# A change to a kernel

A Trainium2 kernel in Tile for eight cores. Each change is traced through the code before it is run; then its result is given, and at the end why.

## The inputs

From the reference program:

~~~python
kernel_name = 'mk_adaln_d1_jaxref_r2_bbaf8e'
~~~

The reference program's inputs, by name, type and shape, before any split over the cores:

~~~text
L0_attn_x: bfloat16 [4, 4096, 512]
L0_attn_w_in: bfloat16 [1024, 512]
L0_attn_b_in: bfloat16 [1024]
L0_attn_w_dt: bfloat16 [512, 512]
L0_attn_b_dt: bfloat16 [512]
L0_attn_A_log: bfloat16 [512, 16]
L0_attn_w_B: bfloat16 [16, 512]
L0_attn_b_B: bfloat16 [16]
L0_attn_w_C: bfloat16 [16, 512]
L0_attn_b_C: bfloat16 [16]
L0_attn_D: bfloat16 [512]
L0_attn_w_out: bfloat16 [512, 512]
L0_attn_b_out: bfloat16 [512]
L0_attn_gamma: bfloat16 [512]
L0_attn_beta: bfloat16 [512]
L0_ffn_Win: bfloat16 [512, 64]
L0_ffn_bin_: bfloat16 [64]
L0_ffn_W1: bfloat16 [64, 16]
L0_ffn_b1: bfloat16 [64, 16]
L0_ffn_W2: bfloat16 [64, 16]
L0_ffn_b2: bfloat16 [64]
L0_ffn_Wout: bfloat16 [64, 512]
L0_ffn_bout: bfloat16 [512]
L0_c: bfloat16 [4, 512]
L0_wmod: bfloat16 [512, 3072]
~~~

## The kernel

This version passes the check below. Parts that the changes do not touch are left out, as marked.

~~~python
import concourse.bass as bass
import concourse.tile as tile
from concourse import mybir
from concourse.libnrt import (
    PhysicalAddress,
    get_dma_mask_from_physical,
    logical_to_physical_core_id,
)
from contextlib import ExitStack
BF = mybir.dt.bfloat16
F32 = mybir.dt.float32
ALU = mybir.AluOpType
AF = mybir.ActivationFunctionType
PSUM = bass.MemoryType.PSUM
POOL = mybir.EngineType.Pool
SP = mybir.EngineType.SP
NOSYNC = mybir.DependencyInfo(mybir.DependencyClass.NoSync, mybir.DependencyReason.DATA)
P = 128
D = 512
KT = 4
N = 16
CH = [512, 1024, 1024, 1024, 512]
BASE = [sum(CH[:i]) for i in range(len(CH))]
NCH = len(CH)
TM = max(CH)
ENG = 8
ENGP = 16
NDA = 5
LA = 4
NC_ = 4
EPS = 1e-5
SQ = 512.0 ** -0.5
def input_shard_spec():
    ab = ("core_a", "core_b")
    return {
        "L0_attn_x": (ab, None, None),
        "L0_c": (ab, None),
        "L0_attn_w_dt": ("hbm", None),
        "L0_attn_b_dt": ("hbm",),
        "L0_attn_A_log": ("hbm", None),
        "L0_attn_D": ("hbm",),
    }
def _pick(mask, n):
    bits = [b for b in range(16) if mask >> b & 1][:n]
    assert len(bits) == n, (mask, n)
    return sum(1 << b for b in bits)
def kernel(tc, ins, outs):
# ... lines 48 to 52 left out
    with es:
        cpool = es.enter_context(tc.tile_pool(name="const", bufs=1))
        gath = [nc.dram_tensor(f"gath{c}", [8, CH[c] // 256, P, D], BF) for c in range(NCH)]
        cdram = [nc.dram_tensor(f"cdram{c}", [N, CH[c]], BF) for c in range(NCH)]
        def const(shape, dt, name):
            return cpool.tile(shape, dt, name=name)
# ... lines 59 to 88 left out
        gts = [const([65, TM // 2], BF, f"gt{i}") for i in range(2)]
        yT = [const([P, 4, CH[c] // 2], BF, f"yT{c}") for c in range(NCH)]
        hTs = [const([P, KT * TM], BF, f"hT{i}") for i in range(2)]
        carry = [const([P, N], F32, f"carry{db}") for db in range(2)]
        hT = [hTs[c % 2][:, 0 : KT * CH[c]].rearrange("p (h k t) -> p h k t", h=2, k=KT) for c in range(NCH)]
        def hcols(c, k, h):
            return hT[c][:, h, k, :] if CH[c] > 512 else hT[c][:, :, k, :]
        xpool = es.enter_context(tc.tile_pool(name="xp", bufs=4))
        lnp = es.enter_context(tc.tile_pool(name="lnp", bufs=1))
        p4 = es.enter_context(tc.tile_pool(name="p4", bufs=4))
        mm = es.enter_context(tc.tile_pool(name="mm", bufs=2, space=PSUM))
        bps = es.enter_context(tc.tile_pool(name="bps", bufs=2, space=PSUM))
        yps = es.enter_context(tc.tile_pool(name="yps", bufs=1, space=PSUM))
        def mmt(shape, dt=F32):
            if R.get("tail"):
                return pmt(shape, dt)
            return mm.tile(shape, dt, name="mm")
        R = {}
        ST = {c: {} for c in range(NCH)}
        def ln_bn(c, nt, part=None):
            st = ST[c]
            if part in (None, 0, "s"):
                st["bn"] = p4.tile([P, 4, 6], F32, name="bn")
                st["mv"] = p4.tile([P, 4, 2], F32, name="bnmv")
# ... lines 113 to 119 left out
            if part in (None, 2, "s"):
                rs = st["rs"] = p4.tile([P, 4], F32, name="rs")
                nc.gpsimd.tensor_scalar(rs[:, 0:nt], mv[:, 0:nt, 1], EPS, None, ALU.add)
                nc.gpsimd.tensor_tensor(rs[:, 0:nt], rs[:, 0:nt], nhalf[:, 0:nt], ALU.pow)
            if part in (None, 3):
                st["xn"] = lnp.tile([P, 4, D], BF, name="xn")
                for i in range(nt):
                    nc.vector.tensor_scalar(st["xn"][:, i, :], st["x"][:, i, :], mv[:, i, 0:1], st["rs"][:, i : i + 1], ALU.subtract, ALU.mult)
        def ln_act(c, nt):
            st = ST[c]
            v = {}
            def tl(n):
                if n not in v:
                    v[n] = p4.tile([P, 4], F32, name=n)
                return v[n]
            def a(i):
                def f():
                    if i == 0:
                        v["junk"] = lnp.tile([P, D], BF, name="junk")
                    nc.scalar.activation(v["junk"][:], st["x"][:, i, :], AF.Identity, accum_out=tl("sm")[:, i : i + 1])
                return f
            def b():
                nc.scalar.activation(tl("nb")[:, 0:nt], tl("sm")[:, 0:nt], AF.Identity, scale=-SQ / 512.0)
            def s(i):
                def f():
                    nc.scalar.activation(v["junk"][:], st["x"][:, i, :], AF.Square, bias=tl("nb")[:, i : i + 1], scale=SQ, accum_out=tl("ss")[:, i : i + 1])
                return f
            def r():
                rs, nm = tl("rs"), tl("nm")
                nc.gpsimd.tensor_scalar(rs[:, 0:nt], tl("ss")[:, 0:nt], EPS, None, ALU.add)
                nc.gpsimd.tensor_tensor(rs[:, 0:nt], rs[:, 0:nt], nhalf[:, 0:nt], ALU.pow)
                nc.gpsimd.tensor_tensor(nm[:, 0:nt], tl("sm")[:, 0:nt], rs[:, 0:nt], ALU.mult)
                nc.gpsimd.tensor_scalar(nm[:, 0:nt], nm[:, 0:nt], -1.0 / 512.0, None, ALU.mult)
            def n(i):
                def f():
                    if i == 0:
                        st["xn"] = lnp.tile([P, 4, D], BF, name="xn")
                    nc.scalar.activation(st["xn"][:, i, :], st["x"][:, i, :], AF.Identity, bias=tl("nm")[:, i : i + 1], scale=tl("rs")[:, i : i + 1])
                return f
            return [a(i) for i in range(nt)], b, [s(i) for i in range(nt)], r, [n(i) for i in range(nt)]
        mk = lambda name, bufs: es.enter_context(tc.tile_pool(name=name, bufs=bufs, reuse_waits="tile"))
# ... lines 161 to 163 left out
        def diag0(hn, q):
            st = ST[0]
            if q == 0:
                st["dg", hn] = pdg.tile([P, 4096], BF, name=f"dg{hn}")[:].rearrange("p (j r e) -> p j r e", j=4, e=8)
            nc.vector.tensor_tensor(
                st["dg", hn][:, q], masks[1][:], st["bt"][:, q, hn * 8 : hn * 8 + 8].unsqueeze(1).to_broadcast([P, P, 8]), ALU.mult
            )
        ENGS = {mybir.EngineType.PE, mybir.EngineType.Activation, mybir.EngineType.DVE, POOL, SP}
        rr = {"i": 0}
        def pmt(shape, dt=F32):
            rr["i"] += 1
            pool, name = ((mm, "mm"), (bps, "b"), (mm, "mm"), (bps, "b"), (yps, "y"))[rr["i"] % 5]
            return pool.tile(shape, dt, name=name)
        def mod_cols(w, off, i, eng, pt):
            for m in range(4):
                for k in range(KT):
                    nc.tensor.matmul(pt[:, m : m + 1], w[:, k, off + m * P : off + (m + 1) * P], cs[:, k : k + 1], start=(k == 0), stop=(k == KT - 1))
            eng(modT[:, i * 4 : i * 4 + 4], pt[:])
        ms = ExitStack()
        ms.enter_context(tc.manual_schedule(engines=ENGS))
        x0 = xpool.tile([P, 4, D], BF, name="x")
        nc.sync.dma_start(out=x0[:], in_=x[0, 0:512, :].rearrange("(i p) d -> p i d", p=P))
        ST[0]["x"] = x0
        with tc.tile_pool(name="setup", bufs=1) as sp:
            def stile(shape, dt, name):
                return sp.tile(shape, dt, name=name)
# ... lines 190 to 212 left out
            nc.sync.dma_start(out=wx[:], in_=g["a_w_in"][0:512, :].rearrange("(t p) d -> p t d", p=P))
            for h_ in (1, 0):
                nc.sync.dma_start(out=wmod[:, :, h_ * D : (h_ + 1) * D], in_=g["wmod"][:, h_ * D : (h_ + 1) * D].rearrange("(t p) d -> p t d", p=P))
            nc.sync.dma_start(out=wxz[:, 0:2, :], in_=g["a_w_in"][bass.ds(half * 256, 256), :].rearrange("(t p) d -> p t d", p=P))
            nc.sync.dma_start(out=wxz[:, 2:4, :], in_=g["a_w_in"][bass.ds(half * 256 + 512, 256), :].rearrange("(t p) d -> p t d", p=P))
# ... lines 218 to 251 left out
            for k in range(KT):
# ... lines 253 to 256 left out
                if k % 2 == 0:
                    nc.scalar.activation(o_, i_, AF.Identity, bias=modT[:, k : k + 1], scale=ca1[:, k : k + 1])
                else:
                    nc.vector.tensor_scalar(o_, i_, ca1[:, k : k + 1], modT[:, k : k + 1], ALU.mult, ALU.add)
            pt = pmt([P, 4])
# ... lines 262 to 267 left out
            nc.vector.tensor_tensor(bBC[:], pt[0:32, 2:3], bCb[:], ALU.add)
            nc.gpsimd.tensor_copy(bX[:], bxzb[:, 0:2])
            nc.gpsimd.tensor_copy(bZ[:], bxzb[:, 2:4])
            nc.gpsimd.tensor_scalar(bZh[:], bZ[:], 0.5, None, ALU.mult)
            nc.gpsimd.tensor_copy(Df[:], Db[:])
            for db in range(2):
                nc.gpsimd.tensor_scalar(diagD[:, db, :], ident[:], Df[:, db : db + 1], None, ALU.mult)
            ptc = pmt([32, 512])
            for k in range(KT):
                nc.tensor.matmul(ptc[:], wT[:, k, 768:800], hcols(0, k, 0), start=(k == 0), stop=(k == KT - 1))
            nc.vector.tensor_scalar(cT[:, 0:512], ptc[:], bBC[:], None, ALU.add)
            nc.gpsimd.dma_start(out=cdram[0][:, :], in_=cT[16:32, 0:512])
            def proj0(m, fn, bias, key):
                ST[0][key] = p3.tile([P, TM], BF, name=key[0])
                pt = pmt([P, 512])
                for k in range(KT):
                    nc.tensor.matmul(pt[:], wT[:, k, m * P : (m + 1) * P], hcols(0, k, 0), start=(k == 0), stop=(k == KT - 1))
                if fn is None:
                    nc.vector.tensor_scalar(ST[0][key][:, 0:512], pt[:], bias, None, ALU.add)
                else:
                    nc.scalar.activation(ST[0][key][:, 0:512], pt[:], fn, bias=bias)
            proj0(4, AF.Softplus, bDT[:, 0:1], ("dt", 0))
            pt = pmt([P, 4, N], BF)
            for j in range(4):
                nc.tensor.transpose(pt[:, j, :], cT[0:16, j:512:4], ident[0:16, 0:16])
            ST[0]["bt"] = p2.tile([P, 8, N], BF, name="bt")
            nc.vector.tensor_copy(ST[0]["bt"][:, 0:4], pt[:])
            proj0(5, AF.Softplus, bDT[:, 1:2], ("dt", 1))
            for k in range(KT):
                pt = pmt([P, D], BF)
                for t in range(4):
                    nc.tensor.transpose(pt[:, t * P : (t + 1) * P], wxz[:, t, k * P : (k + 1) * P], ident[:])
                nc.vector.tensor_copy(wT[:, k, 0:512], pt[:])
                if k < 2:
                    diag0(0, k)
            proj0(0, None, bX[:, 0:1], ("xs", 0))
            nc.vector.tensor_tensor(u0[:], ST[0]["dt", 0][:, 0:512], ST[0]["xs", 0][:, 0:512], ALU.mult)
            pt = pmt([P, 4, P], BF)
            for j in range(4):
                nc.tensor.transpose(pt[:, j, :], u0[:, j:512:4], ident[:])
            diag0(0, 2)
            ST[0]["ut", 0] = p3.tile([P, 8, P], BF, name="ut")
            nc.vector.tensor_copy(ST[0]["ut", 0][:, 0:4], pt[:])
            diag0(0, 3)
        p1 = mk("p1", 1)
        pda = mk("pda", NDA)
        p6 = mk("p6", NC_)
        ph = mk("ph", 4)
        cc = es.enter_context(
            tc.collective(
                replica_groups=[list(range(8))],
                shared_outs=[t[:] for t in yT] + [t[:] for t in hTs] + [t[:, :, :, :] for t in gath],
                sems=3 * NCH,
            )
        )
        def late_setup(lp):
            def lt(shape, dt, name):
                return lp.tile(shape, dt, name=name)
            work = []
            onesf = lt([P, P], F32, "onesf")
            onesb = lt([P, P], BF, "onesb")
            wm = {}
            sm = {}
            def c0():
                nc.gpsimd.memset(onesb[:], 1.0)
                for q in range(2):
                    nc.gpsimd.tensor_copy(masks[2][q * 64 : (q + 1) * 64, :, :], ident[q * 64 : (q + 1) * 64, q * 64 : (q + 1) * 64].unsqueeze(2).to_broadcast([64, 64, 8]))
            def c1():
                nc.gpsimd.memset(onesf[:], 1.0)
                nc.gpsimd.memset(nmean[:], -1.0 / 512.0)
                nc.gpsimd.memset(mcol[:], 1.0 / 512.0)
                nc.gpsimd.memset(mcol2[:, 0:1], -1.0 / 512.0)
                nc.gpsimd.memset(mcol2[:, 1:2], -SQ / 512.0)
                nc.gpsimd.memset(e0[:], 0.0)
                nc.gpsimd.memset(e0[0:1, :], 1.0)
                for gt in gts:
                    nc.gpsimd.memset(gt[64:65, :], 1.0)
            work.append((10, c0))
            work.append((26, c1))
            def small(name, shape, src):
                sm[name] = lt(shape, BF, name)
                nc.sync.dma_start(out=sm[name][:], in_=src)
            def ldm(i):
                wm[i] = xpool.tile([P, KT, D], BF, name="x")
                nc.sync.dma_start(out=wm[i][:], in_=g["wmod"][:, i * D : (i + 1) * D].rearrange("(t p) d -> p t d", p=P))
            def loads():
                load_own(1)
                ldm(2)
            def loads2():
                ldm(3)
                small("w1", [64, N], g["f_W1"][:, :])
                small("w2", [64, N], g["f_W2"][:, :])
                sm["wo"] = lt([P, KT, D], BF, "wo")
                nc.sync.dma_start(out=sm["wo"][:], in_=g["a_w_out"][:, :].rearrange("(t p) d -> p t d", p=P))
                small("gam", [P, 4], g["a_gamma"][:].rearrange("(t p) -> p t", p=P))
                small("bet", [P, 4], g["a_beta"][:].rearrange("(t p) -> p t", p=P))
                small("boutB", [P, D], g["a_b_out"][:].partition_broadcast(P))
                small("win", [P, KT, 64], g["f_Win"][:, :].rearrange("(t p) m -> p t m", p=P))
                small("b1b", [P, 8], g["f_b1"][:, :].flatten().rearrange("(g p) -> p g", p=P))
                small("b2b", [64, 1], g["f_b2"][:].unsqueeze(1))
                small("binb", [64, 1], g["f_bin_"][:].unsqueeze(1))
                sm["woxr"] = lt([65, D], BF, "woxr")
                nc.sync.dma_start(out=sm["woxr"][0:64, :], in_=g["f_Wout"][:, :])
                nc.sync.dma_start(out=sm["woxr"][64:65, :], in_=g["f_bout"][:].unsqueeze(0))
                load_own(0)
            work.append((-2, loads))
            work.append((-1, loads2))
            def mods(i):
                def f():
                    mod_cols(wm[i], 0, i, nc.scalar.copy, mmt([P, 4]))
                    if i < 4:
                        ldm(i + 2)
                return f
            def clamp(src, dst):
                s = lt([P, 4], F32, "cls")
                m = lt([P, 4], F32, "clm")
                nc.vector.tensor_scalar(s[:], src, 0.0, 2.0, ALU.is_ge, ALU.mult)
                nc.vector.scalar_tensor_tensor(m[:], src, -1.0, src, ALU.mult, ALU.max)
                nc.vector.tensor_scalar(m[:], m[:], 0.25, None, ALU.max)
                nc.vector.scalar_tensor_tensor(dst, s[:], -1.0, m[:], ALU.add, ALU.mult)
            def rows(col):
                dgf = lt([P, 4, P], BF, "dgf")
                pt = mmt([P, D])
                for k in range(KT):
                    nc.vector.tensor_scalar(dgf[:, k, :], ident[:], col[:, k : k + 1], None, ALU.mult)
                    nc.tensor.matmul(pt[:, k * P : (k + 1) * P], onesb[:], dgf[:, k, :], start=True, stop=True)
                return pt
            def wo_tr(k):
                def f():
                    pt = mmt([P, D])
                    for t in range(4):
                        nc.tensor.matmul(pt[:], sm["wo"][:, t, k * P : (k + 1) * P], nmean[:], start=(t == 0), stop=False)
                    for t in range(4):
                        nc.tensor.matmul(pt[:, t * P : (t + 1) * P], sm["wo"][:, t, k * P : (k + 1) * P], ident[:], start=False, stop=(t == 3))
                    nc.scalar.copy(woT[:, k, :], pt[:])
                return f
# ... lines 404 to 406 left out
            def bo():
                mu = lt([P, 1], F32, "mu")
                jk = lnp.tile([P, D], BF, name="junk")
                nc.scalar.activation(jk[:], sm["boutB"][:], AF.Identity, scale=-1.0 / 512.0, accum_out=mu[:])
                nc.scalar.activation(boutR[:], sm["boutB"][:], AF.Identity, bias=mu[:])
            work.append((29, bo))
            lv = {}
            def ga():
                gac = lt([P, 4], F32, "gac")
                clamp(modT[:, 8:12], gac[:])
                gg = lt([P, 4], F32, "gg")
                nc.vector.tensor_tensor(gg[:], gac[:], sm["gam"][:], ALU.mult)
                nc.vector.tensor_tensor(Btc[:], gac[:], sm["bet"][:], ALU.mult)
                lv["G"] = rows(gg)
            def ga2():
                nc.scalar.copy(Gm[:], lv.pop("G")[:])
# ... lines 423 to 427 left out
            def gb():
                gbc = lt([P, 4], F32, "gbc")
                clamp(modT[:, 20:24], gbc[:])
                lv["g"] = rows(gbc)
            def gb2():
                lv["w"] = lt([65, D], F32, "woxf")
                nc.vector.tensor_tensor(lv["w"][:], sm["woxr"][:], lv.pop("g")[0:65, :], ALU.mult)
                lv["t"] = rows(Btc)
            def gb3():
                woxf = lv["w"]
                nc.vector.tensor_tensor(woxf[64:65, :], woxf[64:65, :], lv.pop("t")[64:65, :], ALU.add)
                nc.scalar.copy(wox[:], woxf[:])
# ... lines 440 to 442 left out
            def wi():
                cb1 = lt([P, 4], F32, "cb1")
                nc.vector.tensor_scalar(cb1[:], modT[:, 16:20], 1.0, None, ALU.add)
                sbb = lt([P, 4], BF, "sbb")
                nc.vector.tensor_copy(sbb[:], modT[:, 12:16])
                wf = lt([P, KT, 64], F32, "wf")
                for k in range(KT):
                    nc.vector.tensor_scalar(wf[:, k, :], sm["win"][:, k, :], cb1[:, k : k + 1], None, ALU.mult)
                pt = mmt([64, 1])
                for k in range(KT):
                    nc.tensor.matmul(pt[:], sm["win"][:, k, :], sbb[:, k : k + 1], start=(k == 0), stop=(k == KT - 1))
                lv["sb"], lv["wf"] = pt, wf
            def wi2():
                wf = lv["wf"]
                nc.vector.tensor_tensor(sbias[:], lv.pop("sb")[:], sm["binb"][:], ALU.add)
                pt = mmt([P, 64])
                for k in range(KT):
                    nc.tensor.matmul(pt[:], onesf[:], wf[:, k, :], start=(k == 0), stop=(k == KT - 1))
                lv["wm"] = pt
            def wi3():
                pt, wf = lv.pop("wm"), lv["wf"]
                wm_ = lt([P, 64], F32, "wmean")
                nc.vector.tensor_scalar(wm_[:], pt[:], 1.0 / 512.0, None, ALU.mult)
                nc.vector.tensor_tensor(winc[:, :, 0:64], wf[:], wm_[:].unsqueeze(1).to_broadcast([P, KT, 64]), ALU.subtract)
                nc.vector.memset(winc[:, :, 64:65], 1.0 / 512.0)
# ... lines 468 to 471 left out
            def e12():
                m64 = ident[0:64, 0:64].unsqueeze(2).to_broadcast([64, 64, N])
                nc.gpsimd.tensor_tensor(E1[:].rearrange("m g (a i) -> m (g a) i", i=N), m64, sm["w1"][:].unsqueeze(1).to_broadcast([64, 64, N]), ALU.mult)
            def e12a():
                m64 = ident[0:64, 0:64].unsqueeze(2).to_broadcast([64, 64, N])
                E2 = lt([64, 8, P], BF, "E2")
                nc.gpsimd.tensor_tensor(E2[:].rearrange("m g (a i) -> m (g a) i", i=N), m64, sm["w2"][:].unsqueeze(1).to_broadcast([64, 64, N]), ALU.mult)
                st_e["E2"] = E2
            def e12b():
                E2 = st_e["E2"]
                pt = mmt([P, 8, 64], BF)
                for q in range(8):
                    nc.tensor.transpose(pt[:, q, :], E2[:, q, :], ident[0:64, 0:64])
                nc.scalar.copy(W2b[:], pt[:])
                nc.gpsimd.tensor_copy(b1c[:], sm["b1b"][:])
                nc.gpsimd.tensor_copy(b2c[:], sm["b2b"][:])
# ... lines 488 to 491 left out
        def arms(engines):
            for arm in tc.SwitchCoreId(engines, n=512):
                lg = arm.logical
                me = lg % 8
                base = lg - me
                node = arm.node_id_4
                def target(r, n=ENG):
                    ph = logical_to_physical_core_id(base + r, node, trn_type="TRN2")
                    pa = PhysicalAddress.from_phys(ph, node_id=node)
                    m = get_dma_mask_from_physical(int(arm) % 128, ph)
                    return dict(pid=pa.pnc, routing_id=arm.pa.rid, dma_engine_mask=_pick(m, n))
                yield me, target
        def load_own(c):
            if c >= NCH:
                return
            nt = CH[c] // 256
            t = xpool.tile([P, 4, D], BF, name="x")
            nc.sync.dma_start(
                out=t[:, 0:nt, :], in_=x[0, bass.ds(half * (CH[c] // 2) + BASE[c], CH[c] // 2), :].rearrange("(i p) d -> p i d", p=P)
            )
            ST[c]["x"] = t
        NS = 32 * NCH
        sched = {}
        def at(slot, f):
            sched.setdefault(slot, []).append(f)
        def planA12(c, o, bn=False):
# ... lines 518 to 520 left out
            if bn:
                at(o, lambda: ln_bn(c, nt, 0))
                at(o + 1, lambda: ln_bn(c, nt, 1))
                at(o + 2, lambda: ln_bn(c, nt, 2))
                at(o + 5, lambda: ln_bn(c, nt, 3))
                t0 = o + 6
            else:
                fa, fb, fsq, fr, fn = ln_act(c, nt)
                for i in range(nt):
# ... lines 530 to 533 left out
                at(o + 4, fr)
                t0 = o + 10
            def tr(k):
                def f():
                    if k == 0:
                        st["hres"] = p3.tile([P, KT * TM // 2], BF, name="hres")[:, 0 : KT * th].rearrange("p (k t) -> p k t", k=KT)
                    pt = mmt([P, th], BF)
                    for i in range(nt):
                        nc.tensor.transpose(pt[:, i * P : (i + 1) * P], st["xn"][:, i, k * P : (k + 1) * P], ident[:])
                    nc.scalar.activation(st["hres"][:, k, :], pt[:], AF.Identity, bias=modT[:, k : k + 1], scale=ca1[:, k : k + 1])
                return f
            for k in range(KT):
                at(t0 + (k if bn else 2 * (k // 2)), tr(k))
            def send():
                for me, target in arms([POOL]):
                    dst = hT[c][:, me % 2, :, :]
                    cc.remote_dma(dst, st["hres"], remote_sem=cc.sems[2 * NCH + c], **target(me ^ 1, ENGP))
                    cc.remote_dma(dst, st["hres"], remote_sem=cc.sems[2 * NCH + c], **target(me, ENGP))
                cc.wait_inc(cc.sems[2 * NCH + c], 2 * ENGP, acquire=[hT[c]])
            at(t0 + 3, send)
        def partsA3(c):
            st = ST[c]
            T = CH[c]
            J = T // P
            nh = T // 512
            def bc(h):
                def f():
                    if h == 0:
                        st["cT"] = p1.tile([32, TM], BF, name="cT")
                    cT = st["cT"]
                    pt = mmt([32, 512])
                    for k in range(KT):
                        nc.tensor.matmul(pt[:], wT[:, k, 768:800], hcols(c, k, h), start=(k == 0), stop=(k == KT - 1))
                    nc.scalar.activation(cT[:, h * 512 : (h + 1) * 512], pt[:], AF.Identity, bias=bBC[:])
                    if h == nh - 1:
                        nc.sync.dma_start(out=cdram[c][:, :], in_=cT[16:32, 0:T])
                return f
            def btr():
                pt = mmt([P, J, N], BF)
                for j in range(J):
                    nc.tensor.transpose(pt[:, j, :], st["cT"][0:16, j:T:J], ident[0:16, 0:16])
                bt = p2.tile([P, 8, N], BF, name="bt")
                st["btp"] = pt
                st["bt"] = bt
            def btr2():
                nc.scalar.copy(st["bt"][:, 0:J], st.pop("btp")[:])
            def proj(m, h):
                db, kind = m % 2, m // 2
                key = (("xs", "zs", "dt")[kind], db)
                def f():
                    if h == 0:
                        st[key] = p3.tile([P, TM], BF, name=key[0])
                    pt = mmt([P, 512])
                    for k in range(KT):
                        nc.tensor.matmul(pt[:], wT[:, k, m * P : (m + 1) * P], hcols(c, k, h), start=(k == 0), stop=(k == KT - 1))
                    fn = (AF.Identity, AF.Silu, AF.Softplus)[kind]
                    return nc.scalar.activation(st[key][:, h * 512 : (h + 1) * 512], pt[:], fn, bias=(bX, bZ, bDT)[kind][:, db : db + 1])
                return f
            def dtx(db):
                def f():
                    u = p1.tile([P, TM], BF, name="u")
                    nc.vector.tensor_tensor(u[:, 0:T], st["dt", db][:, 0:T], st["xs", db][:, 0:T], ALU.mult)
                    st["u"] = u
                def f2():
                    u = st["u"]
                    pt = mmt([P, J, P], BF)
                    for j in range(J):
                        nc.tensor.transpose(pt[:, j, :], u[:, j:T:J], ident[:])
                    ut = p3.tile([P, 8, P], BF, name="ut")
                    nc.scalar.copy(ut[:, 0:J], pt[:])
                    st["ut", db] = ut
                return f, f2
            def diag(hn, q):
                def f():
                    if q == 0:
                        st["dg", hn] = pdg.tile([P, 4096], BF, name=f"dg{hn}")[:].rearrange("p (j r e) -> p j r e", j=J, e=8)
                    jj = J // 4
                    rg = P * 512 // T
                    (nc.gpsimd if hn == 1 and q < 2 and c > 1 else nc.vector).tensor_tensor(
                        st["dg", hn][:, q * jj : (q + 1) * jj],
                        masks[T // 512][:].unsqueeze(1).to_broadcast([P, jj, rg, 8]),
                        st["bt"][:, q * jj : (q + 1) * jj, hn * 8 : hn * 8 + 8].unsqueeze(2).to_broadcast([P, jj, rg, 8]),
                        ALU.mult,
                    )
                return f
            return bc, (btr, btr2), proj, dtx, diag, nh
        hold = {"on": False, "q": []}
        def emit_exp(f):
            if hold["on"]:
                hold["q"].append(f)
            else:
                f()
        def planA3(c, o):
            bc, btr, proj, dtx, diag, nh = partsA3(c)
            for h in range(nh):
                at(o + (14 if c == 1 else 16) + 2 * h, bc(h))
            for f in btr:
                at(o + (17 if c == 1 else 20), f)
            for h in range(nh):
                at(o + 17 + 2 * h, proj(0, h))
                at(o + 20 + h, proj(1, h))
            def on():
                hold["on"] = True
            def off():
                hold["on"] = False
                for f in hold["q"]:
                    f()
                hold["q"].clear()
            def group(ms_, first):
                grp = [proj(m, h) for m in ms_ for h in range(nh)]
                at(first, on)
                for i, f in enumerate(grp):
                    at(first + (i + 1) // 2, f)
                at(first + len(grp) // 2, off)
            if c == 1:
                group((4, 5), o + 22)
            else:
                group((4, 5) if c + 1 < NCH else (4, 5, 2, 3), o + 23)
            if c + 1 < NCH:
                group((2, 3), o + (40 if c == 1 else 35))
            for db in range(2):
                f1, f2 = dtx(db)
                at(o + 26 + 2 * db, f1)
                at(o + 27 + 2 * db, f2)
            for q in range(4):
                at(o + 25 + q, diag(0, q))
                at(o + 32 + (2 * q if q < 2 and c > 1 else q), diag(1, q))
        STEADY = dict(
            w=9, mn=7, pre=(9, 11, 13, 15), r1=16, d1=18, x1=(19, 20, 21, 22), s0=25, s0b=28, sT=29,
            ffn=(30, 30, 31, 31, 32, 32, 33, 33), g=34, fin=(37, 38, 39, 40), send=41, out=(46, 47, 48, 49),
        )
        FIRST = dict(STEADY, pre=(11, 13))
        LAST3 = dict(
            w=8, mn=6, pre=(8, 9, 11, 13), r1=14, d1=15, x1=(16, 17, 18, 19), s0=20, s0b=22, sT=23,
            ffn=(24, 24, 25, 25, 26, 26, 27, 27), g=28, fin=(29, 30, 31, 32), send=33, out=(38, 39, 40, 41),
        )
        LAST2 = dict(
            w=7, mn=4, pre=(8, 9, 10, 11), r1=12, d1=13, x1=(14, 14, 15, 15), s0=16, s0b=19, sT=20,
            ffn=(20, 20, 21, 21, 22, 22, 23, 23), g=24, fin=(25, 26, 27, 28), send=None,
        )
        TAIL = dict(
            w=0, mn=-2, pre=(1, 2), r1=4, d1=5, x1=(6, 7, 8, 9), s0=10, s0b=12, sT=13,
            ffn=(14, 14, 15, 15, 16, 16, 17, 17), g=18, fin=(19, 20),
        )
        def planC(c, o, S, tail=False):
            st = ST[c]
            th = CH[c] // 2
            nt = th // P
            def wait():
                cc.wait_inc(cc.sems[c], 2 * ENGP, acquire=[yT[c][:]], block_collective=True)
            at(o + S["w"], wait)
            def means():
                pt = mmt([P, 4, 2])
                for i in range(nt):
                    for k in range(KT):
                        nc.tensor.matmul(pt[:, i, :], st["hres"][:, k, i * P : (i + 1) * P], mcol2[:], start=(k == 0), stop=(k == KT - 1))
                st["mn"] = p4.tile([P, 4, 2], F32, name="mn1")
                nc.scalar.copy(st["mn"][:, 0:nt], pt[:, 0:nt])
            at(o + S["mn"], means)
            def pre(i):
                def f():
                    if i == 0:
                        st["yG"] = R["pc"].tile([P, 4, D], BF, name="yG")
                        st["ss"] = p4.tile([P, 4], F32, name="ss2")
                    pt = mmt([P, D])
                    nc.tensor.matmul(pt[:], e0[:], boutR[:], start=True, stop=False)
                    for k in range(KT):
                        nc.tensor.matmul(pt[:, k * P : (k + 1) * P], st["hres"][:, k, i * P : (i + 1) * P], ident[:], start=False, stop=False)
                    for k in range(KT):
                        nc.tensor.matmul(pt[:], yT[c][:, k, i * P : (i + 1) * P], woT[:, k, :], start=False, stop=(k == KT - 1))
                    junk = lnp.tile([P, D], BF, name="junk")
                    ac = dict(scale=SQ, accum_out=st["ss"][:, i : i + 1])
                    if tail:
                        st["pre", i] = pt
                        nc.scalar.activation(junk[:], pt[:], AF.Square, bias=st["mn"][:, i, 1:2], **ac)
                    else:
                        nc.scalar.activation(st["yG"][:, i, :], pt[:], AF.Identity, bias=st["mn"][:, i, 0:1])
                        nc.scalar.activation(junk[:], st["yG"][:, i, :], AF.Square, **ac)
                def f2():
                    if tail:
                        nc.vector.scalar_tensor_tensor(st["yG"][:, i, :], st.pop(("pre", i))[:], st["mn"][:, i, 0:1], Gm[:], ALU.add, ALU.mult)
                    else:
                        nc.vector.tensor_tensor(st["yG"][:, i, :], st["yG"][:, i, :], Gm[:], ALU.mult)
                return f, f2
            for i in range(nt):
                f1, f2 = pre(i)
                at(o + S["pre"][i], f1)
                at(o + S["pre"][i] + (1 if tail else 2), f2)
            def r1():
                rs = p4.tile([P, 4], F32, name="rs1")
                nc.gpsimd.tensor_scalar(rs[:, 0:nt], st["ss"][:, 0:nt], EPS, None, ALU.add)
                nc.gpsimd.tensor_tensor(rs[:, 0:nt], rs[:, 0:nt], nhalf[:, 0:nt], ALU.pow)
                st["rs1"] = rs
            def d1():
                st["dg1"] = R["pc"].tile([P, 4, P], BF, name="dg1")
                for i in range(nt):
                    nc.scalar.activation(st["dg1"][:, i, :], ident[:], AF.Identity, scale=st["rs1"][:, i : i + 1])
            at(o + S["r1"], r1)
            at(o + S["d1"], d1)
            def x1(k):
                def f():
                    if k == 0:
                        st["x1T"] = R["pc"].tile([P, KT, TM // 2], BF, name="x1T")
                        st["sq"] = R["pc"].tile([P, KT, TM // 2], BF, name="sq")
                    pt = mmt([P, th])
                    for i in range(nt):
                        ob = pt[:, i * P : (i + 1) * P]
                        nc.tensor.matmul(ob, st["yG"][:, i, k * P : (k + 1) * P], st["dg1"][:, i, :], start=True, stop=False)
                        nc.tensor.matmul(ob, st["x"][:, i, k * P : (k + 1) * P], ident[:], start=False, stop=True)
                    nc.scalar.activation(st["x1T"][:, k, 0:th], pt[:], AF.Identity, bias=Btc[:, k : k + 1])
                    if tail:
                        nc.vector.tensor_tensor(st["sq"][:, k, 0:th], st["x1T"][:, k, 0:th], st["x1T"][:, k, 0:th], ALU.mult)
                    else:
                        nc.scalar.activation(st["sq"][:, k, 0:th], pt[:], AF.Square, bias=Btc[:, k : k + 1])
                return f
            for k in range(KT):
                at(o + S["x1"][k], x1(k))
            def s0a():
                pt = mmt([P, 4, 66])
                for i in range(nt):
                    for k in range(KT):
                        nc.tensor.matmul(pt[:, i, 0:65], st["x1T"][:, k, i * P : (i + 1) * P], winc[:, k, :], start=(k == 0), stop=(k == KT - 1))
                    for k in range(KT):
                        nc.tensor.matmul(pt[:, i, 65:66], st["sq"][:, k, i * P : (i + 1) * P], mcol[:], start=(k == 0), stop=(k == KT - 1))
                st["ps"] = pt
            def s0a2():
                pt = st.pop("ps")
                s = R["pc"].tile([P, 4, 64], BF, name="s0")
                mv = p4.tile([P, 4, 2], F32, name="mv")
                if tail:
                    nc.vector.tensor_copy(mv[:, 0:nt], pt[:, 0:nt, 64:66])
                    nc.scalar.copy(s[:, 0:nt], pt[:, 0:nt, 0:64])
                else:
                    nc.scalar.copy(mv[:, 0:nt], pt[:, 0:nt, 64:66])
                    nc.scalar.copy(s[:, 0:nt], pt[:, 0:nt, 0:64])
                rs = p4.tile([P, 4], F32, name="rs2")
                ve = nc.vector if tail else nc.gpsimd
                ve.tensor_tensor(rs[:, 0:nt], mv[:, 0:nt, 0], mv[:, 0:nt, 0], ALU.mult)
                ve.tensor_tensor(rs[:, 0:nt], mv[:, 0:nt, 1], rs[:, 0:nt], ALU.subtract)
                ve.tensor_scalar(rs[:, 0:nt], rs[:, 0:nt], 0.0, EPS, ALU.max, ALU.add)
                nc.gpsimd.tensor_tensor(rs[:, 0:nt], rs[:, 0:nt], nhalf[:, 0:nt], ALU.pow)
                st["s0"], st["rs2"] = s, rs
            def s0b():
                st["dg2"] = R["pc"].tile([P, 4, P], BF, name="dg2")
                for i in range(nt):
                    nc.vector.tensor_scalar(st["dg2"][:, i, :], ident[:], st["rs2"][:, i : i + 1], None, ALU.mult)
            def sT():
                pt = mmt([64, th])
                for i in range(nt):
                    nc.tensor.matmul(pt[:, i * P : (i + 1) * P], st["s0"][:, i, :], st["dg2"][:, i, :], start=True, stop=True)
                st["s"] = R["pc"].tile([64, TM // 2], BF, name="s")
                nc.scalar.activation(st["s"][:, 0:th], pt[:], AF.Identity, bias=sbias[:])
            at(o + S["s0"], s0a)
            at(o + S["s0"], s0a2)
            at(o + S["s0b"], s0b)
            at(o + S["sT"], sT)
            def ffn(q):
                def f():
                    if q == 0:
                        st["rl", 0] = R["pc"].tile([P, KT, TM // 2], BF, name="x1T")
                        st["rl", 1] = R["pc"].tile([P, KT, TM // 2], BF, name="sq")
                    pt = mmt([P, th])
                    nc.tensor.matmul(pt[:], E1[:, q, :], st["s"][:, 0:th], start=True, stop=True)
                    if tail and q % 2:
                        nc.vector.tensor_scalar(st["rl", q // 4][:, q % 4, 0:th], pt[:], b1c[:, q : q + 1], 0.0, ALU.add, ALU.max)
                    else:
                        nc.scalar.activation(st["rl", q // 4][:, q % 4, 0:th], pt[:], AF.Relu, bias=b1c[:, q : q + 1])
                return f
            for q in range(8):
                at(o + S["ffn"][q], ffn(q))
            def gacc():
                pt = mmt([64, th])
                for q in range(8):
                    nc.tensor.matmul(pt[:], W2b[:, q, :], st["rl", q // 4][:, q % 4, 0:th], start=(q == 0), stop=(q == 7))
                nc.scalar.activation(gts[c % 2][0:64, 0:th], pt[:], AF.Identity, bias=b2c[:])
            at(o + S["g"], gacc)
            def fin(i):
                def f():
                    if i == 0:
                        st["o"] = R["pc"].tile([P, 4, D], BF, name="x1T")
                    pt = mmt([P, D])
                    nc.tensor.matmul(pt[:], st["dg1"][:, i, :], st["yG"][:, i, :], start=True, stop=False)
                    nc.tensor.matmul(pt[:], ident[:], st["x"][:, i, :], start=False, stop=False)
                    nc.tensor.matmul(pt[:], gts[c % 2][:, i * P : (i + 1) * P], wox[:], start=False, stop=True)
                    if tail and i % 2 == 0:
                        nc.vector.tensor_copy(st["o"][:, i, :], pt[:])
                    else:
                        nc.scalar.copy(st["o"][:, i, :], pt[:])
                    if tail:
                        send(i, i + 1, cc.sems[NCH + c] if i == 0 else cc.sems[2 * NCH])
                return f
            def gsend():
                sem = cc.sems[NCH + c]
                for me, target in arms([POOL]):
                    cc.remote_dma(gath[c][me, :, :, :].rearrange("i p d -> p i d"), st["o"][:, 0:nt, :], remote_sem=sem, **target(0))
            def piece(b_):
                def f():
                    for me, target in arms([POOL, SP]):
                        if me == 0:
                            if b_ == 0:
                                cc.wait_inc(cc.sems[NCH + c], 8 * ENG, acquire=[gath[c][:, :, :, :]])
                            nc.sync.dma_start(
                                out=out[b_, BASE[c] : BASE[c] + CH[c], :].rearrange("t d -> (t d)"),
                                in_=gath[c][2 * b_ : 2 * b_ + 2, :, :, :].rearrange("h i p d -> (h i p d)"),
                            )
                return f
            def send(i0=0, i1=nt, sem=None):
                sem = sem or cc.sems[NCH + c]
                for me, target in arms([POOL, SP]):
                    cc.remote_dma(gath[c][me, i0:i1, :, :].rearrange("i p d -> p i d"), st["o"][:, i0:i1, :], remote_sem=sem, **target(0))
                    if me == 0:
                        cc.wait_inc(sem, 8 * ENG, acquire=[gath[c][:, :, :, :]])
                        for h_ in range(2):
                            t0 = BASE[c] + h_ * th + i0 * P
                            nc.sync.dma_start(
                                out=out[:, t0 : t0 + P, :].rearrange("b t d -> b (t d)"),
                                in_=gath[c][h_::2, i0, :, :].rearrange("b p d -> b (p d)"),
                            )
            for i in range(nt):
                at(o + S["fin"][i], fin(i))
            if S.get("send"):
                at(o + S["send"], gsend)
                for b_ in range(4):
                    at(o + S["out"][b_], piece(b_))
            return [gsend] + [piece(b_) for b_ in range(4)]
        steps = [(c, db, n) for c in range(NCH) for db in range(2) for n in range(N)]
        def emit_b(s):
            if s >= NS:
                return
            c, db, n = steps[s]
            st, T = ST[c], CH[c]
            J, G = T // P, T // 512
            RG = P // G
            bt = bps.tile([P, TM], F32, name="b")
            dg = st["dg", n // 8]
            for e in range(TM // T):
                for j in range(J):
                    for q in range(G):
                        nc.tensor.matmul(
                            bt[:, e * T + q * 512 + j : e * T + q * 512 + 512 : J],
                            st["ut", db][q * RG : (q + 1) * RG, j, :],
                            dg[q * RG : (q + 1) * RG, j, :, (n + e) % 8],
                            start=True,
                            stop=True,
                        )
                R["b", s + e] = bt[:, e * T : (e + 1) * T]
        def next_b(s):
            if s + 1 < NS and CH[steps[s + 1][0]] == TM:
                emit_b(s + 1)
            elif s + 1 < NS and steps[s + 1][1:] == (0, 0):
                emit_b(s + 1)
            if s % 2 == 0 and s + 2 < NS and CH[steps[s + 2][0]] < TM and steps[s + 2][1:] != (0, 0):
                emit_b(s + 2)
        def exp_of(s):
            def f():
                c, db, n = steps[s]
                dA = pda.tile([P, TM], F32, name="dA")
                nc.scalar.activation(dA[:, 0 : CH[c]], ST[c]["dt", db][:, 0 : CH[c]], AF.Exp, scale=negA[:, db, n : n + 1])
                R["dA", s] = dA
            return f
        def emit_c(k):
            if k >= NS // 2:
                return
            c, db, n = steps[2 * k]
            T = CH[c]
            cv = p6.tile([P, 2 * TM], BF, name="C")[:, 0 : 2 * T].rearrange("p (e t) -> p e t", e=2)
            nc.sync.dma_start(out=cv, in_=cdram[c][n : n + 2, :].partition_broadcast(P))
            R["C", k] = cv
        def emit_scan(s):
            c, db, n = steps[s]
            T = CH[c]
            k = s // 2
            if s % 2 == 0:
                R["h", k] = ph.tile([P, 2 * TM], BF, name="h")[:, 0 : 2 * T].rearrange("p (e t) -> p e t", e=2)
            h = R["h", k]
            nc.vector.tensor_tensor_scan(
                h[:, n % 2, :], R.pop(("dA", s))[:, 0:T], R.pop(("b", s)), carry[db][:, n : n + 1] if c else 0.0, ALU.mult, ALU.add
            )
            if s % 2 == 1:
                if c < NCH - 1:
                    nc.gpsimd.tensor_copy(carry[db][:, n - 1 : n + 1], h[:, :, T - 1])
                (nc.vector if s == NS - 1 else nc.gpsimd).tensor_tensor(h, h, R.pop(("C", k)), ALU.mult)
        def emit_y(k):
            if k < 0 or k >= NS // 2:
                return
            c, db, n = steps[2 * k]
            st, T = ST[c], CH[c]
            nh = T // 512
            if n == 0:
                R["y"] = yps.tile([P, TM], F32, name="y")
                for hh in range(nh):
                    nc.tensor.matmul(R["y"][:, hh * 512 : (hh + 1) * 512], diagD[:, db, :], st["xs", db][:, hh * 512 : (hh + 1) * 512], start=True, stop=False)
            h = R.pop(("h", k))
            for e in range(2):
                for hh in range(nh):
                    nc.tensor.matmul(
                        R["y"][:, hh * 512 : (hh + 1) * 512], ident[:], h[:, e, hh * 512 : (hh + 1) * 512], start=False, stop=(n == N - 2 and e == 1)
                    )
        def emit_yz(k):
            if k < 0 or k >= NS // 2 or steps[2 * k][2] != N - 2:
                return
            c, db, n = steps[2 * k]
            st, T = ST[c], CH[c]
            th = T // 2
            if db == 0:
                st["yz"] = [p1.tile([P, TM], BF, name=f"yz{hh}")[:, 0:T].rearrange("p (e t) -> p e t", e=2) for hh in range(2)]
            for hh in range(2):
                nc.vector.tensor_tensor(st["yz"][hh][:, db, :], R["y"][:, hh * th : (hh + 1) * th], st["zs", db][:, hh * th : (hh + 1) * th], ALU.mult)
        def exchange(c):
            def f():
                st = ST[c]
                for me, target in arms([POOL]):
                    hf = me % 2
                    dst = yT[c][:, 2 * hf : 2 * hf + 2, :]
                    cc.remote_dma(dst, st["yz"][1 - hf], remote_sem=cc.sems[c], **target(me ^ 1, ENGP))
                    cc.remote_dma(dst, st["yz"][hf], remote_sem=cc.sems[c], **target(me, ENGP))
            return f
        def slot(s):
            next_b(s)
            if s + LA < NS:
                emit_exp(exp_of(s + LA))
            if s % 2 == 0:
                emit_c(s // 2 + NC_ - 1)
            if s < NS:
                emit_scan(s)
            if s % 2 == 1:
                emit_y(s // 2 - 2)
            else:
                emit_yz(s // 2 - 3)
            for f in sched.pop(s, ()):
                f()
        bc, btr, proj, dtx, diag, nh = partsA3(0)
        zt = {}
        def z_pre(db):
            def f():
                zh = p1.tile([P, 512], BF, name=f"yz0")
                th_ = p1.tile([P, 512], BF, name=f"yz1")
                pt = mmt([P, 512])
                for k in range(KT):
                    nc.tensor.matmul(pt[:], wT[:, k, (2 + db) * P : (3 + db) * P], hcols(0, k, 0), start=(k == 0), stop=(k == KT - 1))
                nc.scalar.activation(zh[:], pt[:], AF.Identity, bias=bZh[:, db : db + 1], scale=0.5)
                nc.scalar.activation(th_[:], pt[:], AF.Tanh, bias=bZh[:, db : db + 1], scale=0.5)
                zt[db] = (zh, th_)
            def f2():
                zh, th_ = zt[db]
                st = ST[0]
                st["zs", db] = p3.tile([P, TM], BF, name="zs")
                nc.vector.scalar_tensor_tensor(st["zs", db][:, 0:512], th_[:], 1.0, zh[:], ALU.add, ALU.mult)
            return f, f2
        with tc.tile_pool(name="late", bufs=1, reuse_waits="tile") as lp:
            ls = late_setup(lp)
            for sl, f in ls:
                if sl == -2:
                    f()
            for k in range(NC_ - 1):
                emit_c(k)
            for sl, f in ls:
                if sl == -1:
                    f()
                elif sl >= 0:
                    at(sl, f)
            ST[0]["hres"] = p3.tile([P, KT * TM // 2], BF, name="hres")[:, 0 : KT * 256].rearrange("p (k t) -> p k t", k=KT)
            nc.sync.dma_start(out=ST[0]["hres"], in_=hT[0][:, bass.ds(half, 1), :, :].rearrange("p o k t -> p (o k) t"))
            at(12, lambda: load_own(2))
            for q in range(4):
                at(1 + q, lambda q=q: diag0(1, q))
            def xs1():
                proj(1, 0)()
            at(3, xs1)
            u1 = dtx(1)
            at(9, u1[0])
            at(10, u1[1])
            for s in range(LA):
                exp_of(s)()
            emit_b(0)
            for db in range(2):
                f1, f2 = z_pre(db)
                at(4 + 8 * db, f1)
                at(6 + 8 * db, f2)
            planA12(1, 0, bn=True)
            def plan(c):
                o = 32 * c
                at(o + (5 if c + 1 < NCH else 4), exchange(c - 1))
                at(o + 8, lambda c=c: load_own(c + 2))
                if c + 1 < NCH:
                    planA12(c + 1, o)
                    planA3(c + 1, o)
                    planC(c - 1, o, {1: FIRST, NCH - 2: LAST3}.get(c, STEADY))
                else:
                    R["out3"] = planC(c - 1, o, LAST2)
            planA3(1, 0)
            for s in range(32):
                slot(s)
            plan(1)
            for s in range(32, 42):
                slot(s)
        R["pc"] = es.enter_context(tc.tile_pool(name="pc", bufs=1, reuse_waits="tile"))
        for s in range(42, 64):
            slot(s)
        for c in range(2, NCH):
            plan(c)
            for s in range(32 * c, 32 * c + 32):
                slot(s)
        ms.close()
        o = NS
        for k in range(NS // 2 - 2, NS // 2):
            emit_y(k)
            emit_yz(k)
        exchange(NCH - 1)()
        for f in R["out3"]:
            f()
        R["tail"] = True
        planC(NCH - 1, o, TAIL, tail=True)
        for s in sorted(sched):
            for f in sched[s]:
                f()
~~~

## The check

Each version is built for the chip and then run in the instruction-level simulator with its race detector on. The run must end, and the outputs must be finite and agree with the reference within bounds. A version can fail by a data race, a semaphore race, a deadlock, NaN or inf, wrong values, a read of memory that it has not written, or a refusal by the build. The simulator fills memory that was never written with NaN and refuses most reads of bytes that still belong to an earlier tile. Tile gives a tile its slot at its first write; tiles of one tag take their slots in the order in which the code first writes them, while other ready work may be reordered; a deadlock over slots is found when the kernel is built. The race detector takes semaphore waits and drains, with what follows from them, as order. Queue order serves between TensorE's matmuls and transposes, except in the row-tile case below; on another engine it does not order a compute instruction's write after an earlier compute instruction's read, whatever the distance. It also counts as data races, when nothing orders them, two engines on one PSUM bank and 32-partition quadrant, reads included; two matmuls from different row tiles of one tiling mode into one bank and quadrant; and two Pool instructions in which different Q7 cores both read or both write the same 16 partitions, the cores being counted from each operand's start partition. A wait on an engine's compute instruction covers its earlier compute instructions. Most reads of SBUF or PSUM bytes last written under another tensor's name are refused, padding included.

## Change 1, to the kernel above

~~~diff
--- before.py
+++ after.py
@@ -317,7 +317,7 @@
             tc.collective(
                 replica_groups=[list(range(8))],
                 shared_outs=[t[:] for t in yT] + [t[:] for t in hTs] + [t[:, :, :, :] for t in gath],
-                sems=3 * NCH,
+                sems=3 * NCH + 1,
             )
         )
         def late_setup(lp):
@@ -625,13 +625,13 @@
                 f()
         def planA3(c, o):
             bc, btr, proj, dtx, diag, nh = partsA3(c)
+            first = 14 if c == 1 else 16
             for h in range(nh):
-                at(o + (14 if c == 1 else 16) + 2 * h, bc(h))
+                at(o + first + h * (2 if c == 1 else 1), bc(h))
+                at(o + (17 if c == 1 else 18) + h, proj(0, h))
+                at(o + (19 if c == 1 else 20) + h, proj(1, h))
             for f in btr:
-                at(o + (17 if c == 1 else 20), f)
-            for h in range(nh):
-                at(o + 17 + 2 * h, proj(0, h))
-                at(o + 20 + h, proj(1, h))
+                at(o + (17 if c == 1 else 22), f)
             def on():
                 hold["on"] = True
             def off():
@@ -643,29 +643,29 @@
                 grp = [proj(m, h) for m in ms_ for h in range(nh)]
                 at(first, on)
                 for i, f in enumerate(grp):
-                    at(first + (i + 1) // 2, f)
-                at(first + len(grp) // 2, off)
+                    at(first + i, f)
+                at(first + len(grp) - 1, off)
             if c == 1:
                 group((4, 5), o + 22)
             else:
-                group((4, 5) if c + 1 < NCH else (4, 5, 2, 3), o + 23)
+                group((4, 5) if c + 1 < NCH else (4, 5, 2, 3), o + 24)
             if c + 1 < NCH:
-                group((2, 3), o + (40 if c == 1 else 35))
+                group((2, 3), o + (40 if c == 1 else 34))
             for db in range(2):
                 f1, f2 = dtx(db)
-                at(o + 26 + 2 * db, f1)
-                at(o + 27 + 2 * db, f2)
+                at(o + (26 if c == 1 else 27) + 2 * db, f1)
+                at(o + (27 if c == 1 else 28) + 2 * db, f2)
             for q in range(4):
                 at(o + 25 + q, diag(0, q))
                 at(o + 32 + (2 * q if q < 2 and c > 1 else q), diag(1, q))
         STEADY = dict(
-            w=9, mn=7, pre=(9, 11, 13, 15), r1=16, d1=18, x1=(19, 20, 21, 22), s0=25, s0b=28, sT=29,
-            ffn=(30, 30, 31, 31, 32, 32, 33, 33), g=34, fin=(37, 38, 39, 40), send=41, out=(46, 47, 48, 49),
+            w=9, mn=7, pre=(9, 11, 13, 15), r1=16, d1=18, x1=(19, 20, 21, 22), s0=23, s0b=26, sT=28,
+            ffn=(29, 29, 30, 30, 31, 31, 32, 32), g=33, fin=(37, 38, 39, 40), send=41, out=(46, 47, 48, 49),
         )
         FIRST = dict(STEADY, pre=(11, 13))
         LAST3 = dict(
-            w=8, mn=6, pre=(8, 9, 11, 13), r1=14, d1=15, x1=(16, 17, 18, 19), s0=20, s0b=22, sT=23,
-            ffn=(24, 24, 25, 25, 26, 26, 27, 27), g=28, fin=(29, 30, 31, 32), send=33, out=(38, 39, 40, 41),
+            w=9, mn=7, pre=(9, 11, 13, 14), r1=15, d1=16, x1=(17, 18, 19, 20), s0=21, s0b=23, sT=24,
+            ffn=(25, 25, 26, 26, 27, 27, 28, 28), g=29, fin=(30, 31, 32, 33), send=34, out=(38, 39, 40, 41),
         )
         LAST2 = dict(
             w=7, mn=4, pre=(8, 9, 10, 11), r1=12, d1=13, x1=(14, 14, 15, 15), s0=16, s0b=19, sT=20,
@@ -846,8 +846,8 @@
                         for h_ in range(2):
                             t0 = BASE[c] + h_ * th + i0 * P
                             nc.sync.dma_start(
-                                out=out[:, t0 : t0 + P, :].rearrange("b t d -> b (t d)"),
-                                in_=gath[c][h_::2, i0, :, :].rearrange("b p d -> b (p d)"),
+                                out=out[:, t0 : t0 + (i1 - i0) * P, :].rearrange("b t d -> b (t d)"),
+                                in_=gath[c][h_::2, i0:i1, :, :].rearrange("b i p d -> b (i p d)"),
                             )
             for i in range(nt):
                 at(o + S["fin"][i], fin(i))
@@ -855,7 +855,7 @@
                 at(o + S["send"], gsend)
                 for b_ in range(4):
                     at(o + S["out"][b_], piece(b_))
-            return [gsend] + [piece(b_) for b_ in range(4)]
+            return send
         steps = [(c, db, n) for c in range(NCH) for db in range(2) for n in range(N)]
         def emit_b(s):
             if s >= NS:
@@ -1020,7 +1020,9 @@
                     planA3(c + 1, o)
                     planC(c - 1, o, {1: FIRST, NCH - 2: LAST3}.get(c, STEADY))
                 else:
-                    R["out3"] = planC(c - 1, o, LAST2)
+                    half_ = planC(c - 1, o, LAST2)
+                    at(o + 27, lambda: half_(0, 2))
+                    R["out3"] = lambda: half_(2, 4, cc.sems[3 * NCH])
             planA3(1, 0)
             for s in range(32):
                 slot(s)
@@ -1040,8 +1042,7 @@
             emit_y(k)
             emit_yz(k)
         exchange(NCH - 1)()
-        for f in R["out3"]:
-            f()
+        R["out3"]()
         R["tail"] = True
         planC(NCH - 1, o, TAIL, tail=True)
         for s in sorted(sched):
~~~

### Trace

1. Hunks in order.
 - Collective: `sems=3 * NCH + 1` gives 16 semaphores, indices 0 to 15.
 - planA3 head: `bc`, `proj(0)`, `proj(1)` and `btr` move. Tags cT (p1), xs (p3), bt (p2), PSUM tags mm.
 - `group`: one projection per slot, `off` at `first + len(grp) - 1`; groups start at 24 and 34 for c > 1. Tags dt, zs, dA. `dtx` moves to 27..30 for c > 1 (tags u, ut).
 - STEADY: s0, s0b, sT, ffn and g earlier. LAST3: nearly everything one slot later. Tags yG, dg1, x1T, sq.
 - `send`: output DMAs cover `i0:i1` blocks. `planC` returns `send`.
 - plan(4): `half_(0, 2)` at slot 155, `half_(2, 4, cc.sems[15])` after the manual schedule closes.

2. Semaphores. Is a count shared? For c=3, `half_(0,2)` uses sems[8]. `gsend` for c=3 is never called, because LAST2 has `send=None`, so sems[8] gets 8 cores × 8 engines = 64 against `wait_inc(sem, 8 * ENG`. The second half uses sems[15]: `wait` takes 0..4, sends and gathers take 5..9, planA12 takes 11..14, and the tail's second block takes `cc.sems[2 * NCH]` = 10. Index 15 is new and unshared, with 64 increments and one wait. No foreign increment can meet either wait.

3. Shapes in `send`. gath[3] is [8, 4, 128, 512]. `gath[c][h_::2, 0:2]` is [4, 2, 128, 512]; i, p and d are contiguous, so it merges to [4, 131072]. The output `t0 : t0 + 256` gives [4, 256·512] = [4, 131072]. For h_=1, i0=2: t0 = BASE + 512 + 256, ending at BASE + 1024. The halves tile chunk 3 exactly. In the tail i1−i0 = 1, which gives the old extent. Source and destination are both DRAM, on SP, with no cast.

4. Does the second half's remote write race with core 0's read of the first? The read covers blocks 0:2 of each row, the later write `gath[c][me, 2:4]`. The bytes are disjoint. The first read follows its own wait of 64. No race.

5. Does core 0's wait inside slot 155 make a cycle? Every core's slot-155 send needs o[:, 0:2], written by fin at 153 and 154. These need the partner's exchange(3) from slot 132. Nothing there needs core 0 past its 155. SP has no later C load to hold up: `emit_c(s // 2 + 3)` reaches k=79 at s=152. After the schedule, exchange(4) is issued before the second wait. No cycle.

6. `o` has the tag x1T in pc, one slot. The tail's x1T is first written after `R["out3"]()` has sent blocks 2:4, so the old tile's readers come earlier in program order.

7. The hold. For c > 1, `on` runs at the end of slot o+24, after the exp for step 28. Exps of steps 29, 30, 31 are held and flushed at the end of slot 27. Scan 28 uses an exp issued at 24 and scan 29 runs at slot 29. For c=1 the first group holds steps 27..29 until slot 25, and the second holds 45..47 until slot 43. Three held exps stay within LA = 4. dA of 27..31 fit five slots: dA 31 needs dA 26's slot, whose scan is in slot 26. Groups of different chunks occupy 22-25, 40-43, 56-59, 66-69, 88-91, 98-101, 120-123: no overlap.

8. dt slots. The p3 count is left out. In the earlier version for c > 1, `proj(5,0)` wrote dt(c,1) at slot 24 while ACT still had to read dt(c−1,1) for later exps up to step 31. With two slots that in-order ACT queue would wait on itself, so there are at least three. With three, after the change dt(c−1,1), dt(c,0) and dt(c,1) are live together: they fit. dt(c,1) takes the slot of dt(c−1,0), last read by the exp of step 15 at slot 11.

9. xs slots. xs(c−1,1) is read by `emit_y` at o+21. For c=1 proj(1,0) moves from 20 to 19. Is a slot free? With three, xs(1,1) takes that of xs(0,0), read last in emit_y at slot 5. It closes. ut(c,1) at 30 takes that of ut(c−1,0), whose last emit_b is at slot 14. zs(4,1) at o+27 takes that of zs(3,0), read by emit_yz at o+20. Each frees first.

10. Producers before readers. c > 1: bc at 16, 17, cdram written at 17, first `emit_c` of the chunk at o+26; btr at 22, diag at 25. dt(c,0) ends at 25 and dtx(0) runs at 27; dt(c,1) ends at 27 and dtx(1) runs at 29. u has one slot: transposes at 28, rewrite at 29. ut(c,0) at 28 precedes emit_b for the next chunk at slot 31. For c=1: dt ends at 25, dtx at 26 and 28. For c=4, nh=1: dt at 24, 25. All ordered.

11. hT reuse across cores. hT(2) and hT(4) share hTs[0]. Last read of hT(2): group (2,3) at 32+37 = 69. Partner's send(4) is at 96+13 = 109 (`t0 + 3`), after wait on sems[2], now at 96+9 = 105 with `block_collective=True`. That wait needs exchange(2), built from zs(2), hence from those matmuls. For hT(1) the last read moves to 43; send(3) at 77 follows the wait at 73, on exchange(1). What block_collective emits is not printed, yet the order wait, then send, survives the move from 104 to 105.

12. planC rows. STEADY: x1 ends at 22, s0 23, s0b 26, sT 28, ffn from 29, g 33, fin 37. `rl` reuses x1T and sq only after s0a's reads at 23. LAST3: pre(3) at 14, its f2 at 16, r1 15, d1 16, x1 from 17, s0 21, sT 24, ffn 25..28, g 29, fin 30..33 (126..129), send 130, pieces 134..137. yG of chunk 2 starts at 105, after fin(3) of chunk 1 at 104. LAST2's yG starts at 136, after 129, and its x1T at 142, after send 130. wait and pre(0) share slot 105, wait being appended first. FIRST's pre at 43 still follows the opening of pc at 42.

13. PSUM mm, two slots. Does any new order hold two? btr/btr2 are appended back to back, as are s0a/s0a2; each proj evacuates itself. At c=1 slot 17 proj(0,0) now precedes btr. A late_setup tile may be held across slots; its exact slots are partly left out, and each moved user takes one more.

14. Weighing: no certain fault was found. The riskiest new access is core 0's wait at slot 155 with its output DMA; `wait_inc(sem, 8 * ENG` against 64 increments of sems[8], on disjoint blocks, closes it. The remaining risk lies in unprinted pool counts and the late mm holders. The forecast is that it passes.

Verdict before the run: it passes the check (chance of passing: 85 in 100).

### Result

The version passed the check.

## Why change 1 passed

A near version deadlocked:

~~~text
concourse.bass_interp.DeadlockException: Deadlock detected!
Tile yG_10968 (needed by I-10981, InstActivation from kernel.py::710) is waiting for a slot of tag 'yG' (without tag= or offset=, a tile's tag is its name) of pool 'pc' (bufs=1); all of that tag's slots are held by yG_6869.
Tile mm_11012 (needed by I-11013, InstMatmult from kernel.py::542) is waiting for a slot of tag 'mm' (without tag= or offset=, a tile's tag is its name) of pool 'mm' (bufs=2); all of that tag's slots are held by mm_10970, mm_11006.
[cut]
~~~

From that version to this one:

~~~diff
--- before.py
+++ after.py
@@ -651,5 +651,5 @@
                 group((4, 5) if c + 1 < NCH else (4, 5, 2, 3), o + 24)
             if c + 1 < NCH:
-                group((2, 3), o + (40 if c == 1 else 35))
+                group((2, 3), o + (40 if c == 1 else 34))
             for db in range(2):
                 f1, f2 = dtx(db)
@@ -661,5 +661,5 @@
         STEADY = dict(
             w=9, mn=7, pre=(9, 11, 13, 15), r1=16, d1=18, x1=(19, 20, 21, 22), s0=23, s0b=26, sT=28,
-            ffn=(29, 29, 30, 30, 31, 31, 32, 32), g=33, fin=(39, 40, 42, 44), send=45, out=(50, 51, 52, 53),
+            ffn=(29, 29, 30, 30, 31, 31, 32, 32), g=33, fin=(37, 38, 39, 40), send=41, out=(46, 47, 48, 49),
         )
         FIRST = dict(STEADY, pre=(11, 13))
~~~

The tight place is the tag yG in pool `pc`, opened with `bufs=1`. Chunk 1's yG is read last by `fin(3)`, through `st["yG"][:, i, :]`; chunk 2's yG is first written by `pre(0)`, on ScalarE. STEADY runs chunk 1 from 64 and `fin=(37, 38, 39, 40)` puts those reads in slots 101 to 104. LAST3 runs chunk 2 from 96 and `pre=(9, 11, 13, 14)` puts the write in 105. All four reads are coded before the write, the last of them one slot earlier, so the slot frees.

The near version has `fin=(39, 40, 42, 44)`: slots 103, 104, 106 and 108. The 105 write then waits for reads coded after it. The other differing line, `group((2, 3), ...)` one slot later, touches no yG. Its message names this: `yG_10968` waits and `yG_6869` holds the only slot. By the order of the numbers, `mm_10970` is pre(0)'s PSUM tile, `mm_11006` fin(2)'s, whose `nc.scalar.copy` sits behind the blocked activation, and `mm_11012` the first transpose of `planA12(4, 96)` in slot 106. That transpose waits on TensorE ahead of fin(3), which closes the cycle.

The deciding rule is the check's: a tile gets its slot at its first write, and tiles of one tag are first written in code order. The 64 against 64 count of each split send also holds.

On a chip. No chip run of this version is shown, and a pass in the simulator leaves that open.

The trace in hindsight. The forecast was right. Step 12 decided it: "yG of chunk 2 starts at 105, after fin(3) of chunk 1 at 104" is exactly the order the near version breaks, though step 14 ranks the slot-155 wait as riskier. Recounted: fin 64+37 to 64+40, pre 96+9, C load k=79 at s=152, groups 66-69 and 98-101. By default `cc.wait_inc` only declares a count and holds no engine: at slot 155 the later copies out of `gath` wait for it, which strengthens step 5. With `block_collective=True` it is a Pool wait that holds this collective's later sends, which closes step 11. Steps 8 and 9 rested on unprinted p3 counts and step 13 on late_setup slots partly left out; the pass settles these doubts for the build and simulator.

To carry over. When a per-chunk slot table changes under a manual schedule, add each chunk's offset and check that a bufs=1 tag's last read in one chunk is coded before its first write in the next.
